# A change to a kernel

A Trainium2 kernel in raw Bass. Each change is traced through the code before it is run; then its result is given, and at the end why.

## The inputs

The reference program's inputs, by name, type and shape:

~~~text
x: float32 [8, 128, 128]
ctx_768: float32 [8, 77, 96]
L0_xattn_q_w: float32 [128, 128]
L0_xattn_q_b: float32 [128]
L0_xattn_kv_w: float32 [96, 256]
L0_xattn_kv_b: float32 [256]
L0_xattn_proj_w: float32 [128, 128]
L0_xattn_proj_b: float32 [128]
L0_ffn_norm_scale: float32 [128]
L0_ffn_wg: float32 [128, 16]
L0_ffn_bg: float32 [16]
L0_ffn_w1: float32 [16, 128, 256]
L0_ffn_b1: float32 [16, 256]
L0_ffn_w2: float32 [16, 128, 128]
L0_ffn_b2: float32 [16, 128]
L1_xattn_Wq: float32 [128, 1024]
L1_xattn_Wk: float32 [96, 1024]
L1_xattn_Wv: float32 [96, 1024]
L1_xattn_Wo: float32 [1024, 128]
L1_xattn_bo: float32 [128]
L1_ffn_Wr: float32 [128, 8]
L1_ffn_br: float32 [8]
L1_ffn_W1: float32 [8, 128, 512]
L1_ffn_b1: float32 [8, 512]
L1_ffn_W2: float32 [8, 512, 128]
L1_ffn_b2: float32 [8, 128]
~~~

## The kernel

This version passes the check below. Parts that the changes do not touch are left out, as marked.

~~~python
from contextlib import ExitStack
import numpy as np
import concourse.bass as bass
from concourse import mybir
ALU = mybir.AluOpType
ACT = mybir.ActivationFunctionType
F32 = mybir.dt.float32
I32 = mybir.dt.int32
U32 = mybir.dt.uint32
AX_X = mybir.AxisListType.X
B = 8
T = 128
D = 128
M = 77
# ... lines 15 to 17 left out
NG = 4
GH = NH // NG
GM = GH * M
E = (16, 8)
TOPK = (4, 1)
CAND = 8
REGION = CAND + 1
TILES = (48, 16)
FF = (128, 512)
WCOL = (2 * 128 + 128 + 2, 512 + 512 + 4)
# ... lines 28 to 34 stand in the diff
C_IOTA = C_ONE + 128
C_HEAD = C_IOTA + 48
C_RB = C_HEAD + 4
# ... lines 38 to 41 left out
def shape_constants():
# ... lines 43 to 49 left out
    c[:, C_RB:C_RB + 16] = np.arange(16) * REGION * 128
    for layer in range(2):
# ... lines 52 to 54 left out
        c[:, o + 1] = REGION * e + t - REGION * E[layer]
# ... lines 56 to 59 left out
def plan_banks():
    job, count = {}, {}
    def use(bank, *what):
        count[bank] = count.get(bank, 0) + 1
# ... lines 64 to 75 left out
    def attention(layer):
        for b in range(B + 3):
# ... lines 78 to 95 left out
            if b < B:
                use("O", "pv", layer, b, 0)
                use("T0", "pT", layer, b, 2)
            if 0 <= b - 2 < B:
                use("M", "logits", layer, b - 2)
            if b < B:
                if layer:
                    use("O", "pv", layer, b, 1)
                use("T1", "pT", layer, b, 3)
# ... lines 105 to 111 left out
    def tables(layer):
        use("O", "count", layer)
        use("O", "pos", layer)
        use("O", "table", layer)
        use("M", "start", layer)
        for n in range(2):
            use(f"T{n}", "gT", layer, n)
# ... lines 119 to 129 stand in the diff
        use(f"S{n % 4}", "k1", n)
        if n == 7:
            tables(0)
    loop(0)
    for n in range(16):
        use(f"S{n % 4}", "v1", n)
    use("M", "xT", 0)
    use("M", "q", 0, 0)
    use("M", "q", 0, 1)
    scores(1, 0)
    attention(1)
# ... lines 141 to 150 stand in the diff
    rows = (REGION * E[0] + 1) * 128
    xs_dram = nc.dram_tensor("dispatched", [rows, D], F32, kind="Internal").ap()
    ys_dram = [nc.dram_tensor(f"expert_out{n}", [TILES[n] * 128, D], F32, kind="Internal").ap() for n in range(2)]
    with ExitStack() as ctx:
        def sb(name, shape, dt=F32):
            return ctx.enter_context(nc.sbuf_tensor(name, shape, dt))
        def sem(name):
            return ctx.enter_context(nc.semaphore(name))
        bank = {n: ctx.enter_context(nc.psum_tensor(f"bank_{n}", [128, 512], F32))
                for n in ("S0", "S1", "S2", "S3", "T0", "T1", "O", "M")}
        filled = {n: sem(f"filled_{n}") for n in bank}
        freed = {n: sem(f"freed_{n}") for n in bank}
        C = sb("C", [128, C_ALL])
        ident = C[:, C_ID:C_ID + 128]
        before = C[:, C_LT:C_LT + 128]
        ones = C[:, C_ONE:C_ONE + 128]
# ... lines 167 to 193 left out
        QT0 = sb("QT0", [128, B * T])
        KX0 = sb("KX0", [128, GH, B * M])
        V0 = sb("V0", [M, B, NH, HD[0] + 1])
        K1 = sb("K1", [128, 8, B * M])
        V1 = sb("V1", [M, B, NH, HD[1] + 1])
# ... lines 199 to 205 stand in the diff
        OS = sb("OS", [128, NH * 64])
        OT = sb("OT", [128, 8, 128])
# ... lines 208 to 237 left out
        table = sb("table", [1, 96], I32)
        region_shift = sb("region_shift", [128, 16])
        red = sb("red", [128, B, 4])
# ... lines 241 to 263 stand in the diff
        zeroed = [sem(f"zeroed{n}") for n in range(REGION)]
        xb_ready = sem("xb_ready")
# ... lines 266 to 280 left out
        ohj_ready = sem("ohj_ready")
        yslot_ready = sem("yslot_ready")
# ... lines 283 to 295 stand in the diff
        def obank(layer, what):
            return "O" if layer else "M"
        def pvbank(layer, g):
            return "M" if layer and g == 2 else "O"
        def pvjob(layer, b, g):
# ... lines 301 to 306 stand in the diff
            xv = x.rearrange("b t d -> t b d")
            sp.dma_start(X[:, 0:4, :], xv[:, 0:4, :]).then_inc(ld_x[0], 16)
            sp.dma_start(X[:, 4:8, :], xv[:, 4:8, :]).then_inc(ld_x[1], 16)
            sp.dma_start(qw_sb[:], q_w).then_inc(ld_a, 16)
            sp.dma_start(qb_sb[:], q_b).then_inc(ld_a, 16)
            sp.dma_start(pb_sb[:], proj_b.partition_broadcast(128)).then_inc(ld_b, 16)
            sp.dma_start(pw_sb[:], proj_w).then_inc(ld_b, 16)
            sp.dma_start(ns_sb[:], norm_s.partition_broadcast(128)).then_inc(ld_b, 16)
            sp.dma_start(wg_sb[:], wg).then_inc(ld_b, 16)
            sp.dma_start(bg_sb[:], bg.partition_broadcast(128)).then_inc(ld_b, 16)
            sp.dma_start(b20_sb[:], b2_0).then_inc(ld_b, 16)
            sp.wait_ge(zero_set, 1)
            xz = xs_dram[0:REGION * E[0] * 128, :].rearrange("(e r p) d -> r p e d", r=REGION, p=128)
            for r in range(REGION):
                sp.dma_start(xz[r], zeros[:, None, :].to_broadcast([128, E[0], D])).then_inc(zeroed[r], 16)
            sp.dma_start(xs_dram[REGION * E[0] * 128:rows, :], zeros[:, :]).then_inc(zeroed[REGION - 1], 16)
            sp.dma_start(Wk_sb[:], Wk).then_inc(ld_c, 16)
            sp.dma_start(Wv_sb[:], Wv).then_inc(ld_c, 16)
            sp.dma_start(Wq_sb[:], Wq).then_inc(ld_c, 16)
            sp.dma_start(Wo_sb[:], Wo).then_inc(ld_c, 16)
            sp.dma_start(bo_sb[:], bo.partition_broadcast(128)).then_inc(ld_c, 16)
            sp.dma_start(Wr_sb[:], Wr).then_inc(ld_c, 16)
# ... lines 329 to 364 stand in the diff
            steps = [0]
            def link(ins):
# ... lines 367 to 372 left out
            def rsqrt_eps(dst, tmp, src, n):
                link(nc.gpsimd.tensor_scalar(tmp, src, EPS, None, ALU.add))
# ... lines 375 to 381 left out
            for b in range(B):
                nc.gpsimd.tensor_tensor(XB[:, b, :], X[:, b, :], pb_sb[:], ALU.add).then_inc(xb_ready, 1)
# ... lines 384 to 392 left out
            def scatter(layer, b):
# ... lines 394 to 396 left out
                for k in range(TOPK[layer]):
                    nc.gpsimd.indirect_dma_start(
                        out=xs_dram, out_offset=bass.IndirectOffsetOnAxis(ap=slot_u[:, b, k:k + 1], axis=0),
                        in_=XN[:, b, :], in_offset=None).then_inc(scattered[layer], 16)
            def gather(layer, b):
                if b >= 2:
                    pool.wait_ge(combined, layer * B + b - 1)
                for k in range(TOPK[layer]):
                    nc.gpsimd.indirect_dma_start(
                        out=G[:, b % 2, k, :], out_offset=None, in_=ys_dram[layer],
                        in_offset=bass.IndirectOffsetOnAxis(ap=yslot[:, b, k:k + 1], axis=0))\
# ... lines 408 to 411 left out
            for b in range(B + 3):
                if 0 <= b - 1 < B:
# ... lines 414 to 438 stand in the diff
            gather(0, 2)
            ln_pow(1)
            for b in range(B + 3):
# ... lines 442 to 444 left out
                    ln_pow(b + 2)
                if 0 <= b - 1 < B:
# ... lines 447 to 454 stand in the diff
        @block.scalar
        def _(act):
# ... lines 457 to 460 left out
            def copy_out(bk, n, dst, src, func=ACT.Copy, **kw):
# ... lines 462 to 469 left out
            copy_out("S0", J("S0", "xT0", 0), XT0[:, 0:512], bank["S0"][:])
            copy_out("S2", J("S2", "q0", 0), QT0[:, 0:512], bank["S2"][:], ACT.Identity, bias=qb_sb[:, 0:1])
            def exps(layer, b, g):
                act.wait_ge(freed[f"S{g}"], J(f"S{g}", "scores", layer, b, g))
                pg = P[:, b % 2, g, :]
                nc.scalar.activation(pg, pg, ACT.Exp, scale=float(HD[layer]) ** -0.5).then_inc(exp_done, 1)
# ... lines 476 to 488 left out
            def q_out(b, n):
                if b >= 2:
                    act.wait_ge(filled["S3"], J("S3", "scores", 1, b - 2, 3))
# ... lines 492 to 536 left out
            def gT_out(layer):
                for n in range(2):
                    bk = f"T{n}"
                    copy_out(bk, J(bk, "gT", layer, n), gfT[0:E[layer], 512 * n:512 * n + 512],
                             bank[bk][0:E[layer], :])
            attention(0)
            for n in range(16):
                bk = f"S{n % 4}"
                c, half = n // 2, n % 2
# ... lines 546 to 578 stand in the diff
                copy_out(bk, J(bk, "v1", n), V1[:, b, 8 * half:8 * half + 8, 0:64],
                         bank[bk][0:M, :].rearrange("p (h d) -> p h d", h=8))
            xT_out(0)
            q_out(0, 0)
# ... lines 583 to 613 stand in the diff
        @block.vector
        def _(dve):
# ... lines 616 to 628 left out
            for n in range(2):
                bk = f"T{n}"
                dve.wait_ge(filled[bk], J(bk, "k0", n))
                for j in range(GH):
                    ins = nc.vector.tensor_scalar(KX0[:, j, 308 * n:308 * n + 308], bank[bk][:, 0:308],
                                                  kvb_sb[:, 0:1], C[:, C_HEAD + j:C_HEAD + j + 1], ALU.add, ALU.mult)
                ins.then_inc(freed[bk], 1)
            for b in range(B):
                dve.wait_ge(ln_rstd, b + 1)
                nc.vector.tensor_scalar(XA[:, b, :], X[:, b, :], mv[:, b, 0:1], rstd[:, b:b + 1],
                                        ALU.subtract, ALU.mult).then_inc(xa_ready, 1)
            dve.wait_ge(filled["S1"], J("S1", "xT0", 1))
            nc.vector.tensor_copy(XT0[:, 512:1024], bank["S1"][:]).then_inc(freed["S1"], 1)
            dve.wait_ge(filled["S3"], J("S3", "q0", 1))
            nc.vector.tensor_scalar(QT0[:, 512:1024], bank["S3"][:], qb_sb[:, 0:1], None, ALU.add)\
                .then_inc(freed["S3"], 1)
            def shift(layer, b, g):
# ... lines 646 to 649 left out
                tb = f"T{g % 2}"
                if b >= 2:
                    dve.wait_ge(filled[tb], J(tb, "pT", layer, b - 2, g))
                elif layer:
                    dve.wait_ge(filled[tb], J(tb, "pT", 0, B - 2 + b, g))
# ... lines 655 to 657 left out
            def pv_out(layer, b, g):
# ... lines 659 to 674 left out
                nc.vector.tensor_tensor(dst, o[:, :, 0:d], recip[:, g, 0:heads, None].to_broadcast([128, heads, d]),
                                        ALU.mult).then_inc(freed[bk], 1)
# ... lines 677 to 686 left out
            def normed(layer, b):
                dve.wait_ge(rt_rstd, layer * B + b + 1)
                if layer == 0:
                    link(nc.vector.tensor_scalar(XF[:, b, :], XR[:, b, :], mv[:, b, 0:1], rstd[:, b:b + 1],
                                                 ALU.subtract, ALU.mult))
                    nc.vector.scalar_tensor_tensor(XN[:, b, :], XF[:, b, :], rrms[:, b:b + 1], ns_sb[:],
                                                   ALU.mult, ALU.mult).then_inc(xn_ready, 1)
                else:
                    nc.vector.tensor_scalar(XN[:, b, :], XR[:, b, :], mv[:, b, 0:1], rstd[:, b:b + 1],
                                            ALU.subtract, ALU.mult).then_inc(xn_ready, 1)
# ... lines 697 to 699 left out
                nc.vector.tensor_tensor(lg[:, 0:e], bank["M"][:, 0:e], br_l[layer][:, 0:e], ALU.add)\
# ... lines 701 to 724 left out
                nc.vector.tensor_tensor(posm[:, 0:e], bank["M"][:, 0:e], C[:, C_RB:C_RB + e], ALU.add)\
# ... lines 726 to 731 left out
            def combine(layer, b):
# ... lines 733 to 735 left out
                per = 16 * k
# ... lines 737 to 748 left out
            def attn_norm(b):
                dve.wait_ge(ln_rstd, B + b + 1)
                nc.vector.tensor_scalar(XA[:, b, :], X2[:, b, :], mv[:, b, 0:1], rstd[:, b:b + 1],
                                        ALU.subtract, ALU.mult).then_inc(xa_ready, 1)
# ... lines 753 to 783 left out
            def tables(layer):
# ... lines 785 to 797 left out
                dve.wait_ge(filled["O"], J("O", "count", layer))
                nc.vector.tensor_tensor(act_c[0:nc_, :], bank["O"][0:nc_, 0:1], C[0:nc_, o:o + 1], ALU.is_gt)\
                    .then_inc(freed["O"], 1)
                dve.wait_ge(freed["O"], J("O", "count", layer))
# ... lines 802 to 804 left out
                nc.vector.tensor_copy(pos_c[0:nc_, :], bank["O"][0:nc_, 0:1]).then_inc(freed["O"], 1)
                dve.wait_ge(freed["O"], J("O", "pos", layer))
                nc.vector.tensor_scalar(ohj[0:nc_, 0:nt], C[0:nc_, C_IOTA:C_IOTA + nt], pos_c[0:nc_, :],
                                        act_c[0:nc_, :], ALU.is_equal, ALU.mult).then_inc(ohj_ready, 1)
                dve.wait_ge(filled["O"], J("O", "table", layer))
                nc.vector.tensor_scalar(table[0:1, 0:nt], bank["O"][0:1, 0:nt], float(REGION * e), None, ALU.add)
                ins = nc.vector.tensor_copy(table[0:1, nt:2 * nt], bank["O"][0:1, nt:2 * nt])
                ins.then_inc(freed["O"], 1)
                dve.wait_ge(freed["O"], J("O", "table", layer))
                dve.wait_ge(filled["M"], J("M", "start", layer))
                nc.vector.tensor_tensor(region_shift[:, 0:e], bank["M"][:, 0:e], C[:, C_RB:C_RB + e], ALU.subtract)\
# ... lines 816 to 824 left out
                nc.vector.tensor_tensor(yslot[:, :, 0:k], red[:, :, 0:k], slot_f[:, :, 0:k], ALU.add)\
                    .then_inc(yslot_ready, 1)
                for b in range(B):
                    ins = nc.vector.tensor_tensor(gfp[:, b, 0:k, 0:e], hot[:, b, 0:k, 0:e],
                                                  gates[:, b, 0:k, None].to_broadcast([128, k, e]), ALU.mult)
                link(ins)
                for b in range(B):
                    ins = nc.vector.tensor_reduce(gf[:, b, 0:e], gfp[:, b, 0:k, 0:e].rearrange("p k e -> p e k"),
                                                  AX_X, ALU.add)
                ins.then_inc(gf_ready, 1)
            def base(layer):
                if layer == 0:
                    link(nc.vector.tensor_tensor(XR[:], XR[:], XF[:], ALU.add))
                for n in range(2):
                    bk = f"T{n}"
                    dve.wait_ge(filled[bk], J(bk, "b2", layer, n))
                    xr = XR[:, 4 * n:4 * n + 4, :]
                    nc.vector.tensor_tensor(xr, bank[bk][:].rearrange("p (b d) -> p b d", b=4), xr, ALU.add)\
                        .then_inc(freed[bk], 1)
                dve.wait_ge(freed["T1"], J("T1", "b2", layer, 1))
# ... lines 845 to 871 stand in the diff
            attn_norm(0)
            attn_norm(1)
# ... lines 874 to 890 stand in the diff
        def _(pe):
            def use(bk, n):
# ... lines 893 to 896 left out
            for n in range(2):
                bk = f"T{n}"
# ... lines 899 to 909 left out
            for n in range(2):
                bk = f"S{n}"
# ... lines 912 to 916 left out
            for n in range(2):
                bk = f"S{2 + n}"
                o = use(bk, J(bk, "q0", n))
                pe.wait_ge(freed[f"S{n}"], J(f"S{n}", "xT0", n))
                nc.tensor.matmul(o[:], qw_sb[:], XT0[:, 512 * n:512 * n + 512], start=True, stop=True)\
                    .then_inc(filled[bk], 1)
            def scores(layer, b):
                if layer == 0 and b == 0:
                    for n in range(2):
                        pe.wait_ge(freed[f"T{n}"], J(f"T{n}", "k0", n))
                        pe.wait_ge(freed[f"S{2 + n}"], J(f"S{2 + n}", "q0", n))
                for g in range(NG):
                    use(f"S{g}", J(f"S{g}", "scores", layer, b, g))
                if layer == 0:
                    for g in range(NG):
                        r = slice(32 * g, 32 * g + 32)
                        nc.tensor.matmul(bank[f"S{g}"][:, 0:GM], QT0[r, T * b:T * b + T],
                                         KX0[r, :, M * b:M * b + M], start=True, stop=True)\
                            .then_inc(filled[f"S{g}"], 1)
                else:
                    pe.wait_ge(freed["M"], J("M", "q", b, 1))
                    if b == 0:
                        for n in range(4):
                            pe.wait_ge(freed[f"S{n}"], J(f"S{n}", "k1", 12 + n))
# ... lines 941 to 948 left out
            def probsT(layer, b, g):
                bk = f"T{g % 2}"
                o = use(bk, J(bk, "pT", layer, b, g))
                pe.wait_ge(exp_done, S_OFF[layer] + NG * b + g + 1)
# ... lines 953 to 955 left out
            def pv(layer, b, g):
# ... lines 957 to 962 left out
                if layer == 1 and b == 0 and g == 0:
                    for m in range(4):
                        pe.wait_ge(freed[f"S{m}"], J(f"S{m}", "v1", 12 + m))
                tb = f"T{g % 2}"
                pe.wait_ge(freed[tb], J(tb, "pT", layer, b, g))
# ... lines 968 to 976 left out
            def outT(layer, b, n):
                bk = obank(layer, "oT")
                o = use(bk, J(bk, "oT", layer, b, n))
                if layer:
# ... lines 981 to 983 left out
                    for c in range(4):
                        cc = 4 * n + c
# ... lines 986 to 1002 left out
            def xnT(layer, b):
                o = use("M", J("M", "xnT", layer, b))
                pe.wait_ge(xn_ready, layer * B + b + 1)
                nc.tensor.transpose(o[:, 0:128], XN[:, b, :], ident).then_inc(filled["M"], 1)
# ... lines 1007 to 1009 left out
                nc.tensor.matmul(o[:, 0:e], XNT[:], wr_l[layer][:], start=True, stop=True).then_inc(filled["M"], 1)
# ... lines 1011 to 1018 left out
            def xT(b):
                o = use("M", J("M", "xT", b))
                pe.wait_ge(xa_ready, B + b + 1)
                nc.tensor.transpose(o[:, 0:128], XA[:, b, :], ident).then_inc(filled["M"], 1)
            def q(b, n):
                o = use("M", J("M", "q", b, n))
                pe.wait_ge(freed["M"], J("M", "xT", b))
                for c in range(4):
                    cc = 4 * n + c
# ... lines 1028 to 1062 left out
            def tables(layer):
# ... lines 1064 to 1083 left out
                for m in range(2):
                    ps = use(f"T{m}", J(f"T{m}", "gT", layer, m))
                    pe.wait_ge(gf_ready, layer + 1)
                    for c in range(4):
                        ins = nc.tensor.transpose(ps[0:e, 128 * c:128 * c + 128], gf[:, 4 * m + c, 0:e], ident)
                    ins.then_inc(filled[f"T{m}"], 1)
                for m in range(2):
                    ps = use(f"T{m}", J(f"T{m}", "b2", layer, m))
# ... lines 1092 to 1095 left out
                    ins.then_inc(filled[f"T{m}"], 1)
# ... lines 1097 to 1099 left out
            for n in range(16):
                bk = f"S{n % 4}"
                c, half = n // 2, n % 2
                o = use(bk, J(bk, "k1", n))
                nc.tensor.matmul(o[:, 0:308], Wk_sb[:, 128 * c:128 * c + 128], ctx_sb[:, 308 * half:308 * half + 308],
# ... lines 1105 to 1138 stand in the diff
                o = use(bk, J(bk, "v1", n))
                nc.tensor.matmul(o[0:M, :], ctx_sb[:, M * b:M * b + M], Wv_sb[:, 512 * half:512 * half + 512],
                                 start=True, stop=True).then_inc(filled[bk], 1)
            xT(0)
            q(0, 0)
            q(0, 1)
# ... lines 1145 to 1182 stand in the diff
def kernel(x, ctx_768, L0_xattn_q_w, L0_xattn_q_b, L0_xattn_kv_w, L0_xattn_kv_b, L0_xattn_proj_w, L0_xattn_proj_b,
           L0_ffn_norm_scale, L0_ffn_wg, L0_ffn_bg, L0_ffn_w1, L0_ffn_b1, L0_ffn_w2, L0_ffn_b2,
           L1_xattn_Wq, L1_xattn_Wk, L1_xattn_Wv, L1_xattn_Wo, L1_xattn_bo,
# ... lines 1186 to 1190 left out
    w1, b1 = a(L0_ffn_w1), a(L0_ffn_b1)
    pack0 = np.concatenate([w1[:, :, 0::2], w1[:, :, 1::2], a(L0_ffn_w2), b1[:, 0::2, None], b1[:, 1::2, None]], axis=2)
    W2 = a(L1_ffn_W2).reshape(8, 4, 128, 128).transpose(0, 2, 1, 3).reshape(8, 128, 512)
    pack1 = np.concatenate([a(L1_ffn_W1), W2, a(L1_ffn_b1).reshape(8, 4, 128).transpose(0, 2, 1)], axis=2)
    arrays = {
        "x": a(x),
        "ctxT": a(ctx_768).reshape(B * M, DC).T,
# ... lines 1198 to 1201 left out
        "kv_b": a(L0_xattn_kv_b).reshape(2, 128).T,
# ... lines 1203 to 1227 left out
~~~

## The check

Each version is built for the chip and then run in the instruction-level simulator with its race detector on. The run must end, and the outputs must be finite and agree with the reference within bounds. A version can fail by a data race, a semaphore race, a deadlock, NaN or inf, wrong values, a read of memory that it has not written, or a refusal by the build. The simulator fills memory that was never written with NaN and refuses most reads of bytes that still belong to an earlier tile.

## Change 1, to the kernel above

~~~diff
--- before.py
+++ after.py
@@ -28,7 +28,10 @@
 EPS = 1e-5
 LIMIT = 7.0
 ALPHA = 1.702
-UNROLL = (4, 2)
+UNIT = (2, 1)
+DEPTH = 4
+TURNS = tuple(TILES[n] // (UNIT[n] * DEPTH) for n in range(2))
+LAG_H, LAG_HS, LAG_Y = 1, 2, (3, 2)
 C_ID = 0
 C_LT = C_ID + 128
 C_ONE = C_LT + 128
@@ -119,11 +122,9 @@
         for n in range(2):
             use(f"T{n}", "b2", layer, n)
     def loop(layer):
-        turns = TILES[layer] // UNROLL[layer]
-        for bank, per in LOOP_USES[layer].items():
-            count[bank] = count.get(bank, 0)
+        for bank, per in LOOP_USES.items():
             job[(bank, "loop", layer)] = count[bank]
-            count[bank] += per * turns
+            count[bank] += per * TURNS[layer]
     scores(0, 0)
     attention(0)
     for n in range(16):
@@ -141,10 +142,7 @@
     tables(1)
     loop(1)
     return job
-LOOP_USES = (
-    {"T0": 1, "T1": 1, "S0": 1, "S1": 1, "S2": 1, "S3": 1, "O": 1, "M": 1},
-    {"T0": 1, "T1": 1, "S0": 1, "S1": 1, "S2": 1, "S3": 1, "O": 1, "M": 1},
-)
+LOOP_USES = {"T0": 2, "T1": 2, "S0": 1, "S1": 1, "S2": 1, "S3": 1, "O": 2, "M": 2}
 def build(nc, x, ctxT, cst, q_w, q_b, kv_w, kv_b, proj_w, proj_b, norm_s, wg, bg, wp0, b2_0,
           Wq, Wk, Wv, Wo, bo, Wr, br, wp1, b2_1, out):
     job = plan_banks()
@@ -199,7 +197,8 @@
         XT1 = sb("XT1", [128, 128])
         QT1 = sb("QT1", [128, 2, 8, 128])
         XT0 = QT1[:, 0, :, :].rearrange("p c t -> p (c t)")
-        P = sb("P", [128, 2, NG, GM])
+        scratch = sb("scratch", [128, 2 * NG * GM])
+        P = scratch[:].rearrange("p (s g c) -> p s g c", s=2, g=NG)
         PT = sb("PT", [M, NG, GH * 128])
         negmax = sb("negmax", [128, NG, GH])
         recip = sb("recip", [128, NG, NH])
@@ -241,23 +240,20 @@
         yslot = sb("yslot", [128, B, 4], U32)
         gfT = sb("gfT", [16, B * 128])
         G = sb("G", [128, 2, 4, 128])
-        w0 = sb("w0", [128, 4, WCOL[0]])
-        w1 = sb("w1", [128, 2, WCOL[1]])
-        xin = sb("xin", [128, 4, 128])
+        wring = sb("wring", [128, DEPTH * max(UNIT[n] * WCOL[n] for n in range(2))])
+        w0 = wring[:, 0:DEPTH * UNIT[0] * WCOL[0]].rearrange("p (u c) -> p u c", c=WCOL[0])
+        w1 = wring[:, 0:DEPTH * UNIT[1] * WCOL[1]].rearrange("p (u c) -> p u c", c=WCOL[1])
+        xin = sb("xin", [128, 8, 128])
         xeT = sb("xeT", [128, 4, 128])
-        ha = sb("ha", [128, 4, 128])
-        hb = sb("hb", [128, 4, 128])
-        th = sb("th", [128, 4, 128])
-        hu = sb("hu", [128, 4, 128])
-        hs = sb("hs", [128, 4, 128])
+        ha, hb, th, hu = (scratch[:, 512 * n:512 * n + 512].rearrange("p (u t) -> p u t", u=4) for n in range(4))
+        hs = sb("hs", [128, 8, 128])
         h1 = (ha, hb)
-        yo = sb("yo", [128, 4, 128])
+        yo = sb("yo", [128, 8, 128])
         ld_x = [sem(f"ld_x{n}") for n in range(2)]
         ld_a = sem("ld_a")
         ld_b = sem("ld_b")
         ld_c = sem("ld_c")
         dve_step = sem("dve_step")
-        act_step = sem("act_step")
         pool_step = sem("pool_step")
         ones_v = sem("ones_v")
         zero_set = sem("zero_set")
@@ -283,13 +279,13 @@
         base_ready = sem("base_ready")
         gathered = [sem(f"gathered{n}") for n in range(2)]
         combined = sem("combined")
-        x_in = [[sem(f"x_in{n}_{u}") for u in range(UNROLL[n])] for n in range(2)]
-        w_in = [[sem(f"w_in{n}_{u}") for u in range(UNROLL[n])] for n in range(2)]
+        x_in = [[sem(f"x_in{n}_{q}") for q in range(DEPTH)] for n in range(2)]
+        w_in = [[sem(f"w_in{n}_{q}") for q in range(DEPTH)] for n in range(2)]
         bias_up = sem("bias_up")
         th_ready = sem("th_ready")
         hs_ready = sem("hs_ready")
-        y_out = [sem(f"y_out{n}") for n in range(2)]
-        y_copied = [sem(f"y_copied{n}") for n in range(2)]
+        y_out = [[sem(f"y_out{n}_{half}") for half in range(2)] for n in range(2)]
+        hu_ready = sem("hu_ready")
         out_done = sem("out_done")
         def J(b, *what):
             return job[(b, *what)]
@@ -301,6 +297,28 @@
             bk = pvbank(layer, g)
             return bk, J(bk, "pv", layer, b, g if layer else 0)
         S_OFF = (0, B * NG)
+        def tbank(q):
+            return f"T{q % 2}"
+        def hbank(q):
+            return f"S{q}"
+        def ybank(q):
+            return ("O", "M")[q % 2]
+        def unit_use(bk, layer, i, d, q):
+            per = LOOP_USES[bk]
+            return i * per + (J(bk, "loop", layer) + per * d + (q // 2 if per == 2 else 0) + 1)
+        def expert_loop(engine, step, layer, deepest):
+            for p in range(DEPTH):
+                step(0, p, True, False)
+            with engine.Fori(1, TURNS[layer]) as i:
+                for p in range(DEPTH):
+                    step(i, p, False, False)
+            for p in range(deepest):
+                step(TURNS[layer], p, False, True)
+        def at(p, lag, first, last):
+            d, q = (p - lag) // DEPTH, (p - lag) % DEPTH
+            if first and d < 0 or last and d >= 0:
+                return None
+            return d, q
         block = ctx.enter_context(nc.Block())
         @block.sync
         def _(sp):
@@ -329,36 +347,25 @@
             sp.dma_start(br_sb[:], br.partition_broadcast(128)).then_inc(ld_c, 16)
             sp.dma_start(b21_sb[:], b2_1).then_inc(ld_c, 16)
             for layer in range(2):
-                U = UNROLL[layer]
-                turns = TILES[layer] // U
-                wp, wbuf = ((wp0, w0), (wp1, w1))[layer]
                 sp.wait_ge(freed["O"], J("O", "table", layer))
                 sp.wait_ge(scattered[layer], 16 * B * TOPK[layer])
                 sp.wait_ge(zeroed[REGION - 1], 32)
-                lb = [J(f"T{u // 2}", "loop", layer) for u in range(U)] if layer == 0 else [J(f"T{u}", "loop", 1) for u in range(U)]
-                def turn(i, first):
-                    for u in range(U):
-                        j = i * U + u
-                        tb = f"T{u // 2}" if layer == 0 else f"T{u}"
-                        row = sp.value_load(table[0:1, bass.ds(j, 1)], min_val=0, max_val=REGION * E[layer])
-                        row = sp.snap(row * 128)
-                        own_weights = layer == 1 or u % 2 == 1
-                        if own_weights:
-                            ex = sp.value_load(table[0:1, bass.ds(j + TILES[layer], 1)], min_val=0, max_val=E[layer] - 1)
-                        if not first:
-                            sp.wait_ge(filled[tb], i + J(tb, "loop", layer))
-                        sp.dma_start(xin[:, u, :], xs_dram[bass.ds(row, 128), :]).then_inc(x_in[layer][u], 16)
-                        if own_weights:
-                            if not first:
-                                yb = ("O", "M")[u // 2] if layer == 0 else ("O", "M")[u]
-                                sp.wait_ge(filled[yb], i + J(yb, "loop", layer))
-                            sp.dma_start(wbuf[:, u, :], wp[bass.ds(ex, 1), :, :].rearrange("e p n -> p (e n)"))\
-                                .then_inc(w_in[layer][u], 16)
-                turn(0, True)
-                with sp.Fori(1, turns) as i:
-                    turn(i, False)
+                unit = UNIT[layer]
+                def load_x(i, p, first, last):
+                    rows_at = []
+                    for u in range(unit):
+                        row = sp.value_load(table[0:1, bass.ds((i * DEPTH + p) * unit + u, 1)],
+                                            min_val=0, max_val=REGION * E[layer])
+                        rows_at.append(sp.snap(row * 128))
+                    if not first:
+                        sp.wait_ge(filled[tbank(p)], unit_use(tbank(p), layer, i, -1, p))
+                    for u in range(unit):
+                        sp.dma_start(xin[:, unit * p + u, :], xs_dram[bass.ds(rows_at[u], 128), :])\
+                            .then_inc(x_in[layer][p], 16)
+                expert_loop(sp, load_x, layer, 0)
             for n in range(2):
-                sp.wait_ge(y_out[n], 16 * (TILES[n] // UNROLL[n]))
+                for half in range(2):
+                    sp.wait_ge(y_out[n][half], 16 * TURNS[n])
             sp.wait_ge(out_done, 16 * B)
         @block.gpsimd
         def _(pool):
@@ -414,25 +421,32 @@
                     route_rstd(0, b - 1)
                 if 0 <= b - 3 < B:
                     scatter(0, b - 3)
+            def load_w(layer):
+                unit = UNIT[layer]
+                wp, wbuf = ((wp0, w0), (wp1, w1))[layer]
+                def step(i, p, first, last):
+                    if not last:
+                        experts = [pool.value_load(table[0:1, bass.ds((i * DEPTH + p) * unit + u + TILES[layer], 1)],
+                                                   min_val=0, max_val=E[layer] - 1) for u in range(unit)]
+                        if not first:
+                            pool.wait_ge(filled[ybank(p)], unit_use(ybank(p), layer, i, -1, p))
+                        for u in range(unit):
+                            pool.dma_start(wbuf[:, unit * p + u, :],
+                                           wp[bass.ds(experts[u], 1), :, :].rearrange("e p n -> p (e n)"))\
+                                .then_inc(w_in[layer][p], 16)
+                    if layer == 0:
+                        where = at(p, 2, first, last)
+                        if where:
+                            d, q = where
+                            pool.wait_ge(w_in[0][q], 32 * i + 32 * (d + 1))
+                            nc.gpsimd.tensor_tensor(w0[:, 2 * q:2 * q + 2, 385], w0[:, 2 * q:2 * q + 2, 385],
+                                                    ones[:, 0:2], ALU.add).then_inc(bias_up, 1)
+                return step
             pool.wait_ge(freed["O"], J("O", "table", 0))
-            def turn(i, first):
-                for u in (0, 2):
-                    j = i * UNROLL[0] + u
-                    ex = pool.value_load(table[0:1, bass.ds(j + TILES[0], 1)], min_val=0, max_val=E[0] - 1)
-                    if not first:
-                        yb = ("O", "M")[u // 2]
-                        pool.wait_ge(filled[yb], i + J(yb, "loop", 0))
-                    pool.dma_start(w0[:, u, :], wp0[bass.ds(ex, 1), :, :].rearrange("e p n -> p (e n)"))\
-                        .then_inc(w_in[0][u], 16)
-                for u in range(UNROLL[0]):
-                    pool.wait_ge(w_in[0][u], i * 16 + 16)
-                    nc.gpsimd.tensor_tensor(w0[:, u, 385:386], w0[:, u, 385:386], ones[:, 0:1], ALU.add)\
-                        .then_inc(bias_up, 1)
-            turn(0, True)
-            with pool.Fori(1, TILES[0] // UNROLL[0]) as i:
-                turn(i, False)
+            expert_loop(pool, load_w(0), 0, 2)
             pool.wait_ge(yslot_ready, 1)
-            pool.wait_ge(y_out[0], 16 * (TILES[0] // UNROLL[0]))
+            for half in range(2):
+                pool.wait_ge(y_out[0][half], 16 * TURNS[0])
             gather(0, 0)
             gather(0, 1)
             ln_pow(0)
@@ -447,8 +461,11 @@
                     route_rstd(1, b - 1)
                 if 0 <= b - 3 < B:
                     scatter(1, b - 3)
+            pool.wait_ge(freed["O"], J("O", "table", 1))
+            expert_loop(pool, load_w(1), 1, 0)
             pool.wait_ge(yslot_ready, 2)
-            pool.wait_ge(y_out[1], 16 * (TILES[1] // UNROLL[1]))
+            for half in range(2):
+                pool.wait_ge(y_out[1][half], 16 * TURNS[1])
             pool.wait_ge(combined, B)
             for b in range(B):
                 gather(1, b)
@@ -546,33 +563,46 @@
                 copy_out(bk, J(bk, "k1", n), K1[:, c, 308 * half:308 * half + 308], bank[bk][:, 0:308])
                 if n == 7:
                     gT_out(0)
-            def turn0(i):
-                for q in range(2):
-                    tb, yb = f"T{q}", ("O", "M")[q]
-                    s2 = slice(2 * q, 2 * q + 2)
-                    act.wait_ge(filled[tb], i + 1 + J(tb, "loop", 0))
-                    nc.scalar.activation(xeT[:, s2, :], bank[tb][:, 0:256].rearrange("p (u t) -> p u t", u=2),
-                                         ACT.Copy).then_inc(freed[tb], 1)
-                for q in range(2):
-                    s2 = slice(2 * q, 2 * q + 2)
-                    for u in (2 * q, 2 * q + 1):
-                        act.wait_ge(freed[f"S{u}"], i + 1 + J(f"S{u}", "loop", 0))
-                    nc.scalar.activation(th[:, s2, :], ha[:, s2, :], ACT.Tanh, scale=ALPHA / 2).then_inc(th_ready, 1)
-                for q in range(2):
-                    yb = ("O", "M")[q]
-                    s2 = slice(2 * q, 2 * q + 2)
-                    act.wait_ge(filled[yb], i + 1 + J(yb, "loop", 0))
-                    nc.scalar.activation(yo[:, s2, :], bank[yb][:, 0:256].rearrange("p (u t) -> p u t", u=2),
-                                         ACT.Copy, scale=0.5).then_inc(freed[yb], 1)
-                for q in range(2):
-                    yb = ("O", "M")[q]
-                    act.wait_ge(freed[yb], i + 1 + J(yb, "loop", 0))
-                act.dma_start(ys_dram[0][bass.ds(i * 512, 512), :].rearrange("(u p) d -> p u d", p=128),
-                              yo[:, :, :]).then_inc(y_out[0], 16)
-                act.wait_ge(y_out[0], 16 * i + 16)
-            turn0(0)
-            with act.Fori(1, TILES[0] // UNROLL[0]) as i:
-                turn0(i)
+            def expert_steps(layer):
+                unit = UNIT[layer]
+                w = 128 * unit
+                def step(i, p, first, last):
+                    if not last:
+                        if not first or p >= 2:
+                            d, q = (p - 2) // DEPTH, (p - 2) % DEPTH
+                            act.wait_ge(filled[hbank(q)], unit_use(hbank(q), layer, i, d, q))
+                        tb = tbank(p)
+                        act.wait_ge(filled[tb], unit_use(tb, layer, i, 0, p))
+                        x0 = unit * (p % 2)
+                        nc.scalar.activation(xeT[:, x0:x0 + unit, :],
+                                             bank[tb][:, 0:w].rearrange("p (u t) -> p u t", u=unit), ACT.Copy)\
+                            .then_inc(freed[tb], 1)
+                    where = at(p, LAG_H, first, last)
+                    if layer == 0 and where:
+                        d, q = where
+                        s2 = slice(2 * (q % 2), 2 * (q % 2) + 2)
+                        act.wait_ge(freed[hbank(q)], unit_use(hbank(q), 0, i, d, q))
+                        nc.scalar.activation(th[:, s2, :], ha[:, s2, :], ACT.Tanh, scale=ALPHA / 2)\
+                            .then_inc(th_ready, 1)
+                    where = at(p, LAG_Y[layer], first, last)
+                    if where:
+                        d, q = where
+                        yb, half = ybank(q), q // 2
+                        if q % 2 == 0 and (d == 0 and not first or last):
+                            act.wait_ge(y_out[layer][half], 16 * i + 16 * d)
+                        act.wait_ge(filled[yb], unit_use(yb, layer, i, d, q))
+                        nc.scalar.activation(yo[:, unit * q:unit * q + unit, :],
+                                             bank[yb][:, 0:w].rearrange("p (u t) -> p u t", u=unit),
+                                             ACT.Copy, scale=(0.5, 1.0)[layer]).then_inc(freed[yb], 1)
+                        if q % 2 == 1:
+                            for r in (q - 1, q):
+                                act.wait_ge(freed[ybank(r)], unit_use(ybank(r), layer, i, d, r))
+                            act.dma_start(
+                                ys_dram[layer][bass.ds(i * (4 * w) + (4 * d + 2 * half) * w, 2 * w), :]
+                                .rearrange("(u p) d -> p u d", p=128),
+                                yo[:, 2 * half * unit:2 * (half + 1) * unit, :]).then_inc(y_out[layer][half], 16)
+                return step
+            expert_loop(act, expert_steps(0), 0, LAG_Y[0])
             for n in range(16):
                 bk = f"S{n % 4}"
                 b, half = n // 2, n % 2
@@ -583,31 +613,7 @@
             q_out(0, 1)
             attention(1)
             gT_out(1)
-            def turn1(i):
-                for u in range(2):
-                    tb = f"T{u}"
-                    act.wait_ge(filled[tb], i + 1 + J(tb, "loop", 1))
-                    nc.scalar.activation(xeT[:, u, :], bank[tb][:, 0:128], ACT.Copy).then_inc(freed[tb], 1)
-                for u in range(2):
-                    hbk = f"S{2 * u}"
-                    act.wait_ge(filled[hbk], i + 1 + J(hbk, "loop", 1))
-                    for c in range(2):
-                        ins = nc.scalar.activation(h1[u][:, c, :], bank[hbk][:, 128 * c:128 * c + 128], ACT.Relu,
-                                                   bias=w1[:, u, 1024 + c:1025 + c])
-                    ins.then_inc(freed[hbk], 1)
-                for u in range(2):
-                    yb = ("O", "M")[u]
-                    act.wait_ge(filled[yb], i + 1 + J(yb, "loop", 1))
-                    nc.scalar.activation(yo[:, u, :], bank[yb][:, 0:128], ACT.Copy).then_inc(freed[yb], 1)
-                for u in range(2):
-                    yb = ("O", "M")[u]
-                    act.wait_ge(freed[yb], i + 1 + J(yb, "loop", 1))
-                act.dma_start(ys_dram[1][bass.ds(i * 256, 256), :].rearrange("(u p) d -> p u d", p=128),
-                              yo[:, 0:2, :]).then_inc(y_out[1], 16)
-                act.wait_ge(y_out[1], 16 * i + 16)
-            turn1(0)
-            with act.Fori(1, TILES[1] // UNROLL[1]) as i:
-                turn1(i)
+            expert_loop(act, expert_steps(1), 1, LAG_Y[1])
             for b in range(B):
                 act.wait_ge(combined, B + b + 1)
                 act.dma_start(out[b], X[:, b, :]).then_inc(out_done, 16)
@@ -845,27 +851,42 @@
             attention(0)
             tables(0)
             base(0)
-            def turn0(i):
-                for u in range(4):
-                    hbk = f"S{u}"
-                    n = i + 1 + J(hbk, "loop", 0)
-                    dve.wait_ge(filled[hbk], n)
-                    dve.wait_ge(bias_up, 4 * i + u + 1)
-                    nc.vector.tensor_scalar(ha[:, u, :], bank[hbk][:, 0:128], w0[:, u, 384:385], LIMIT, ALU.add, ALU.min)
-                    nc.vector.tensor_scalar(hb[:, u, :], bank[hbk][:, 128:256], w0[:, u, 385:386], LIMIT + 1.0,
-                                            ALU.add, ALU.min).then_inc(freed[hbk], 1)
-                    dve.wait_ge(freed[hbk], n)
-                for q in range(2):
-                    s2 = slice(2 * q, 2 * q + 2)
-                    dve.wait_ge(th_ready, 2 * i + q + 1)
-                    nc.vector.scalar_tensor_tensor(hu[:, s2, :], th[:, s2, :], 1.0, ha[:, s2, :], ALU.add, ALU.mult)\
-                        .then_inc(y_copied[0], 1)
-                    dve.wait_ge(y_copied[0], 2 * i + q + 1)
-                    nc.vector.scalar_tensor_tensor(hs[:, s2, :], hb[:, s2, :], 1.0 - LIMIT, hu[:, s2, :],
-                                                   ALU.max, ALU.mult).then_inc(hs_ready, 1)
-            turn0(0)
-            with dve.Fori(1, TILES[0] // UNROLL[0]) as i:
-                turn0(i)
+            def expert_steps(layer):
+                def step(i, p, first, last):
+                    where = at(p, LAG_H, first, last)
+                    if where:
+                        d, q = where
+                        hbk = hbank(q)
+                        n = unit_use(hbk, layer, i, d, q)
+                        dve.wait_ge(filled[hbk], n)
+                        if layer == 0:
+                            dve.wait_ge(bias_up, DEPTH * i + DEPTH * d + q + 1)
+                            if not first or p > LAG_HS:
+                                dve.wait_ge(hs_ready, DEPTH * i + DEPTH * d + q - 1)
+                            for u in range(2):
+                                v, wt = 2 * (q % 2) + u, 2 * q + u
+                                nc.vector.tensor_scalar(ha[:, v, :], bank[hbk][:, 256 * u:256 * u + 128],
+                                                        w0[:, wt, 384:385], LIMIT, ALU.add, ALU.min)
+                                ins = nc.vector.tensor_scalar(hb[:, v, :], bank[hbk][:, 256 * u + 128:256 * u + 256],
+                                                              w0[:, wt, 385:386], LIMIT + 1.0, ALU.add, ALU.min)
+                        else:
+                            for c in range(4):
+                                ins = nc.vector.tensor_scalar(h1[q % 2][:, c, :], bank[hbk][:, 128 * c:128 * c + 128],
+                                                              w1[:, q, 1024 + c:1025 + c], 0.0, ALU.add, ALU.max)
+                        ins.then_inc(freed[hbk], 1)
+                    where = at(p, LAG_HS, first, last)
+                    if layer == 0 and where:
+                        d, q = where
+                        s2 = slice(2 * (q % 2), 2 * (q % 2) + 2)
+                        number = DEPTH * i + DEPTH * d + q + 1
+                        dve.wait_ge(th_ready, number)
+                        nc.vector.scalar_tensor_tensor(hu[:, s2, :], th[:, s2, :], 1.0, ha[:, s2, :],
+                                                       ALU.add, ALU.mult).then_inc(hu_ready, 1)
+                        dve.wait_ge(hu_ready, number)
+                        nc.vector.scalar_tensor_tensor(hs[:, 2 * q:2 * q + 2, :], hb[:, s2, :], 1.0 - LIMIT,
+                                                       hu[:, s2, :], ALU.max, ALU.mult).then_inc(hs_ready, 1)
+                return step
+            expert_loop(dve, expert_steps(0), 0, LAG_HS)
             dve.wait_ge(ld_c, LD_C)
             combine(0, 0)
             combine(0, 1)
@@ -874,17 +895,7 @@
             attention(1)
             tables(1)
             base(1)
-            def turn1(i):
-                for u in range(2):
-                    hbk = f"S{2 * u + 1}"
-                    dve.wait_ge(filled[hbk], i + 1 + J(hbk, "loop", 1))
-                    for c in range(2):
-                        ins = nc.vector.tensor_scalar(h1[u][:, 2 + c, :], bank[hbk][:, 128 * c:128 * c + 128],
-                                                      w1[:, u, 1026 + c:1027 + c], 0.0, ALU.add, ALU.max)
-                    ins.then_inc(freed[hbk], 1)
-            turn1(0)
-            with dve.Fori(1, TILES[1] // UNROLL[1]) as i:
-                turn1(i)
+            expert_loop(dve, expert_steps(1), 1, LAG_H)
             for b in range(B):
                 combine(1, b)
         @block.tensor
@@ -1105,34 +1116,49 @@
                                  start=True, stop=True).then_inc(filled[bk], 1)
                 if n == 7:
                     tables(0)
-            def turn0(i, first):
-                for p in range(2):
-                    tb = f"T{p}"
-                    pe.wait_ge(freed[tb], i + J(tb, "loop", 0))
-                    for u in (2 * p, 2 * p + 1):
-                        pe.wait_ge(x_in[0][u], 16 * i + 16)
-                        ins = nc.tensor.transpose(bank[tb][:, 128 * (u % 2):128 * (u % 2) + 128], xin[:, u, :], ident)
-                    ins.then_inc(filled[tb], 1)
-                for u in range(4):
-                    hbk, tb = f"S{u}", f"T{u // 2}"
-                    if u % 2 == 0:
-                        pe.wait_ge(freed[tb], i + 1 + J(tb, "loop", 0))
-                    pe.wait_ge(freed[hbk], i + J(hbk, "loop", 0))
-                    pe.wait_ge(w_in[0][u], 16 * i + 16)
-                    nc.tensor.matmul(bank[hbk][:, 0:128], w0[:, u, 0:128], xeT[:, u, :], start=True, stop=True)
-                    nc.tensor.matmul(bank[hbk][:, 128:256], w0[:, u, 128:256], xeT[:, u, :], start=True, stop=True)\
-                        .then_inc(filled[hbk], 1)
-                for p in range(2):
-                    yb = ("O", "M")[p]
-                    pe.wait_ge(freed[yb], i + J(yb, "loop", 0))
-                    pe.wait_ge(hs_ready, 2 * i + p + 1)
-                    for u in (2 * p, 2 * p + 1):
-                        ins = nc.tensor.matmul(bank[yb][:, 128 * (u % 2):128 * (u % 2) + 128], hs[:, u, :],
-                                               w0[:, u, 256:384], start=True, stop=True)
-                    ins.then_inc(filled[yb], 1)
-            turn0(0, True)
-            with pe.Fori(1, TILES[0] // UNROLL[0]) as i:
-                turn0(i, False)
+            def expert_steps(layer):
+                unit = UNIT[layer]
+                def step(i, p, first, last):
+                    if not last:
+                        tb = tbank(p)
+                        pe.wait_ge(freed[tb], unit_use(tb, layer, i, 0, p) - 1)
+                        pe.wait_ge(x_in[layer][p], 16 * unit * i + 16 * unit)
+                        for u in range(unit):
+                            ins = nc.tensor.transpose(bank[tb][:, 128 * u:128 * u + 128], xin[:, unit * p + u, :], ident)
+                        ins.then_inc(filled[tb], 1)
+                    where = at(p, LAG_H, first, last)
+                    if where:
+                        d, q = where
+                        tb, hbk = tbank(q), hbank(q)
+                        pe.wait_ge(freed[tb], unit_use(tb, layer, i, d, q))
+                        pe.wait_ge(freed[hbk], unit_use(hbk, layer, i, d, q) - 1)
+                        pe.wait_ge(w_in[layer][q], 16 * unit * i + 16 * unit * (d + 1))
+                        wbuf = (w0, w1)[layer]
+                        for c in range(4):
+                            u, half = (c // 2, c % 2) if layer == 0 else (0, c)
+                            ins = nc.tensor.matmul(bank[hbk][:, 128 * c:128 * c + 128],
+                                                   wbuf[:, unit * q + u, 128 * half:128 * half + 128],
+                                                   xeT[:, unit * (q % 2) + u, :], start=True, stop=True)
+                        ins.then_inc(filled[hbk], 1)
+                    where = at(p, LAG_Y[layer], first, last)
+                    if where:
+                        d, q = where
+                        yb = ybank(q)
+                        pe.wait_ge(freed[yb], unit_use(yb, layer, i, d, q) - 1)
+                        if layer == 0:
+                            pe.wait_ge(hs_ready, DEPTH * i + DEPTH * d + q + 1)
+                            for u in range(2):
+                                ins = nc.tensor.matmul(bank[yb][:, 128 * u:128 * u + 128], hs[:, 2 * q + u, :],
+                                                       w0[:, 2 * q + u, 256:384], start=True, stop=True)
+                        else:
+                            pe.wait_ge(freed[hbank(q)], unit_use(hbank(q), 1, i, d, q))
+                            for c in range(4):
+                                ins = nc.tensor.matmul(bank[yb][:, 0:128], h1[q % 2][:, c, :],
+                                                       w1[:, q, 512 + 128 * c:640 + 128 * c],
+                                                       start=(c == 0), stop=(c == 3))
+                        ins.then_inc(filled[yb], 1)
+                return step
+            expert_loop(pe, expert_steps(0), 0, LAG_Y[0])
             for n in range(16):
                 bk = f"S{n % 4}"
                 b, half = n // 2, n % 2
@@ -1145,38 +1171,7 @@
             scores(1, 0)
             attention(1)
             tables(1)
-            def turn1(i):
-                for u in range(2):
-                    tb = f"T{u}"
-                    pe.wait_ge(freed[tb], i + J(tb, "loop", 1))
-                    pe.wait_ge(x_in[1][u], 16 * i + 16)
-                    nc.tensor.transpose(bank[tb][:, 0:128], xin[:, u, :], ident).then_inc(filled[tb], 1)
-                for u in range(2):
-                    tb = f"T{u}"
-                    pe.wait_ge(freed[tb], i + 1 + J(tb, "loop", 1))
-                    pe.wait_ge(w_in[1][u], 16 * i + 16)
-                    for half in range(2):
-                        hbk = f"S{2 * u + half}"
-                        pe.wait_ge(freed[hbk], i + J(hbk, "loop", 1))
-                        for c in range(2):
-                            cc = 2 * half + c
-                            ins = nc.tensor.matmul(bank[hbk][:, 128 * c:128 * c + 128],
-                                                   w1[:, u, 128 * cc:128 * cc + 128], xeT[:, u, :],
-                                                   start=True, stop=True)
-                        ins.then_inc(filled[hbk], 1)
-                for u in range(2):
-                    yb = ("O", "M")[u]
-                    pe.wait_ge(freed[yb], i + J(yb, "loop", 1))
-                    for half in range(2):
-                        hbk = f"S{2 * u + half}"
-                        pe.wait_ge(freed[hbk], i + 1 + J(hbk, "loop", 1))
-                    for c in range(4):
-                        ins = nc.tensor.matmul(bank[yb][:, 0:128], h1[u][:, c, :],
-                                               w1[:, u, 512 + 128 * c:640 + 128 * c], start=(c == 0), stop=(c == 3))
-                    ins.then_inc(filled[yb], 1)
-            turn1(0)
-            with pe.Fori(1, TILES[1] // UNROLL[1]) as i:
-                turn1(i)
+            expert_loop(pe, expert_steps(1), 1, LAG_Y[1])
 LD_A = 16 * 6
 LD_B = 16 * 6
 LD_C = 16 * 8
~~~

### Trace

1. Hunks in order.
 - Constants: `UNIT=(2,1)`, `DEPTH=4`, `TURNS=(6,4)`, `LAG_H=1`, `LAG_HS=2`, `LAG_Y=(3,2)`.
 - `plan_banks` and `LOOP_USES`: T0, T1, O, M get 2 uses a turn, S0 to S3 get 1.
 - `scratch` now backs `P` and `ha, hb, th, hu`. `wring` backs `w0` and `w1`. `xin`, `hs`, `yo` grow to 8 slots.
 - Semaphores: `x_in`, `w_in` per slot, `y_out` per half, `hu_ready` added, `act_step` and `y_copied` removed.
 - Helpers `tbank`, `hbank`, `ybank`, `unit_use`, `expert_loop`, `at`.
 - SP loads only x. Pool loads all weights and adds 1 to column 385.
 - ACT: xeT copy, tanh, y copy, y store. DVE: h, hu, hs, and the whole layer-1 relu. PE: transpose, h, y, skewed.

2. Space. Old floats per partition: w0 1544, w1 2056, xin 512, xeT 512, five 512 tiles 2560, yo 512, P 2·4·308 = 2464, in all 10160. New: wring 4·1028 = 4112, xin 1024, xeT 512, scratch 2464, hs 1024, yo 1024, again 10160. The four views of scratch end at 2048, below 2464. w0 needs 3088 of 4112. No growth.

3. Bank numbers. `unit_use` for T0, slot 2, turn 0 gives J+2; slot 0 of turn 1 gives 2+J+1 = J+3. For S2 at i=1, d=-1: 1+J-1+1 = J+1, the turn-0 use. Totals 2·6 and 1·6 match `per * TURNS[layer]`. Epilogues: layer-0 PE and ACT run p=0..2 with lag 3 and so cover q=1,2,3; DVE and Pool run p=0,1 with lag 2 and cover q=2,3; layer 1 with lag 2 covers q=2,3 and DVE with lag 1 covers q=3. All units are covered once.

4. Input side. SP refills `xin` slot p after `filled[tbank(p)]` reaches the use of turn i-1, so the transpose has read it. Layer 0 posts 32 per slot and turn on `x_in[0][p]`, and PE waits for `16 * unit * i + 16 * unit` = 32i+32, the full sum of both DMAs. The next pair is not issued until that wait has passed. Closed.

5. Weights. Can Pool overwrite a slot in use? Unit s waits for y(s-4). PE has then read all its columns, and y(s-4) followed `hs_ready`, so DVE has read columns 384 and 385. In layer 1, y waits for `freed[hbank(q)]`, so the relu biases have been read. Pool's bias add waits for 32i+32(d+1): unit 0 wants 32, unit 3 at i=1, p=1 wants 32. `w0[:, 2q:2q+2, 385]` and `ones[:, 0:2]` are both [128,2] in SBUF. The layer-1 view of `wring` is first written after Pool's wait on `freed["O"]` for table 1, behind all layer-0 readers. Closed.

6. Does the skew cycle? Pool step s waits for y(s-4) and then adds the bias of s-2. y(s-4) needs hs(s-4), for which DVE must first pass h(s-3), whose bias comes at Pool step s-1. PE reaches y(s-4) at its step s-1, after h(s-2), which needs raw weights, the xeT copy of ACT step s-2 and its S bank freed by DVE after h(s-6). ACT reaches that copy after th(s-4), with bias s-4 already done. Every need points backwards, so no cycle.

7. Scratch in layer 0. DVE writes ha, hb for s after `hs_ready` ≥ s-1, so hs(s-2) is complete, and th(s-2) with it. First turn: s=0 and 1 skip, s=2 (p=3) waits for 1; s=3 (i=1, p=0) waits for 2. ACT writes th(s) after `freed[hbank(q)]`, which follows that same DVE wait. hu is read only after `hu_ready`. The read of ha and hb after their write passes through freed, ACT and `th_ready`. PE's last probability transposes precede `filled[S]` of the loop, so P is free. Layer-1 attention writes P after the gathers, which depend on stores of y, hence on the finished DVE work. Closed.

8. xeT, hs, h1. ACT copies unit s after filled h(s-2), so the two xeT halves are safe. hs has four unit slots; h(s) filled at PE step s+1 lies behind y(s-3), so y(s-4) is past. h1[s%2] in layer 1: filled h(s) comes at PE step s+1, y(s-2) at step s. The Trainium skill states that matmuls complete in program order. Closed.

9. yo. ACT writes `yo[:, unit * q:unit * q + unit, :]`, and after odd q a DMA reads `yo[:, 2 * half * unit:2 * (half + 1) * unit, :]` and increments `y_out[layer][half]`. Is that read finished before the half is rewritten? The guard is `if q % 2 == 0 and (d == 0 and not first or last)`. Layer 0, lag 3: p=0 gives d=-1, q=1; p=1 gives d=-1, q=2; p=2 gives d=-1, q=3; p=3 gives d=0, q=0.
 - Half 0: q=0 has d=0, so turn i waits for `y_out[0][0]` ≥ 16i. At i=1 that is 16, the store of turn 0. Covered.
 - Half 1: q=2 is met only with d=-1. In the Fori body `last` is False and `d == 0` is False, so the wait is not emitted at all.

10. By hand for half 1. At i=1, p=1 and p=2, ACT writes yo slots 4:6 and 6:8 for turn 0 and issues the store on `y_out[0][1]`. At i=2, p=1 it writes yo[:, 4:6] for turn 1. It waits there for `filled[tbank(1)]`, `filled[hbank(3)]`, `freed` of S0, and `filled["O"]`. Does one of them carry the store's completion? Those come from PE and DVE, and no engine waits on `y_out[0][1]` inside the loop; Pool and SP wait only after it. The previous wait on `y_out[0][0]` ≥ 16, at i=1, p=3, concerns the half-0 store. The Trainium skill says DMA completion is not FIFO per issuing engine, and that only the completion semaphore shows it. So nothing orders the SBUF read with the rewrite. It repeats for i=3, 4 and 5. The epilogue waits for 16·6-16 = 80, but only before the last rewrite.

11. Layer 1, lag 2: q=2 is met at p=0 with d=-1, again without a wait, and q=0 at p=2 with d=0 has one. The same gap exists there, met later.

12. Remaining checks. Store rows in layer 0: i·1024+(4d+2·half)·256; i=1, d=-1, half 1 gives 512, and 512 rows; the last reaches row 6144 = 48·128. Final waits of 16·6 and 16·4 match the number of stores per half. Since each half sends 16 per turn, the full counts are right and nothing hangs.

13. Weighing. The bank counts, rings, aliases and cross-engine order close. One fault remains, present on every turn of the Fori from i=2: an ACT write of `yo` half 1 against the previous store's read. In time the store may well be finished by then, so values could come out right, but the order is absent from the program and a race detector that goes by ordering meets it in layer 0. Forecast: a data race in SBUF on `yo`.

Verdict before the run: it fails with a data race (chance of passing: 10 in 100).

### Result

The version failed with a data race.

~~~text
RaceCondition: Single-core race (core 0)
WRITE(yo) without proper synchronization with prior op READ(yo) that updates y_out0_1 to 16, but this WRITE only waited on y_out0_1 >= 0. The prior op is SDMA packets on HWDGE queue of Activation (qActDynamicHW) engines 0,1,2,3,4,5,6,7,8,9,10,11,12,13,14,15 (#5 on engine 0).
Prior Instruction I-1898 : ACT DMACopy out=[dt.float32@expert_out0_set:R[Activation_tmp_1896][[128, 128], [16384, 4], [1, 128]], R64[Activation_bcreg1_lo:Activation_bcreg1_hi]] in=[dt.float32@yo_set+512:[[1024, 128], [128, 4], [1, 128]], R64[Activation_bcreg1_lo:Activation_bcreg1_hi]] queue=qActDynamicHW mode=Copy oob_is_err=True cce_op=AluOpType.bypass single_packet=False ant_dge_precooked=True  update:S[y_out0_1]+=16
Current Instruction I-1878 : ACT Activation wait:S[filled_O]>=R[Activation_tmp_1875] out=[dt.float32@yo_set+512:[[1024, 128], [1, 256]]] in=[dt.float32@bank_O_set:[[512, 128], [1, 256]], 0, 0.5, 0] func=ActivationFunctionType.Copy  update:S[freed_O]++1
~~~

## Trying a fix

Steps 9 and 10 of the trace found this fault: `Current Instruction I-1878` rewrites `yo` half 1, waiting for `filled_O`, while `Prior Instruction I-1898` still reads it under `y_out0_1`. The guard must cover d=-1 too; step 11 names the same gap in layer 1, cured by the same line.

~~~diff
--- before.py
+++ after.py
@@ -589,5 +589,5 @@
                         d, q = where
                         yb, half = ybank(q), q // 2
-                        if q % 2 == 0 and (d == 0 and not first or last):
+                        if q % 2 == 0 and not first:
                             act.wait_ge(y_out[layer][half], 16 * i + 16 * d)
                         act.wait_ge(filled[yb], unit_use(yb, layer, i, d, q))
~~~

At every q=0 or q=2 outside the first turn, ACT now waits for 16·(i+d), exactly the earlier stores of that half. At i=1, d=-1 the wait is for 0; the epilogue keeps 80 in layer 0 and 48 in layer 1. Those stores were issued earlier by ACT, so no cycle arises, and later stores follow the wait. The small risks are one more register-valued wait in the loop body and a fault hidden behind the first. Chance of passing: 89 in 100.

The patched version passed the check.

The run confirms that the ordering fault is gone in the simulator; the patched version was not run on a chip. The patch cures it: each half of `yo` is rewritten only after its own previous store has finished, and no part of the change is given up. The wait for 0 at i=1, d=-1 adds no order. The same line serves layer 1, and no other printed place needs mending.

## Why change 1 failed

The deciding rule comes from the Trainium skill's page on DMA: completion is not FIFO per issuing engine, and only the full increment shows that a transfer is over. Before the change, `act.wait_ge(y_out[0], 16 * i + 16)` and its layer-1 twin right after each store protected `yo`. On a chip, a slow store could read the next turn's outputs and write wrong rows to `expert_out0`; how often is not run.

The trace in hindsight. The forecast was right, and by the real cause. Steps 9 and 10 decided it. Recounted: the 10160 floats before and after, the thresholds 16i and 80, the store row 512 and the end at 6144 all hold, as do the bias thresholds of step 5 and the first-turn exemptions of step 7. The failing run reported the layer-0 pair alone. Layer 1 (step 11) has the same gap, which no run reported; the patched version closes it with the same guard, since q=2 there waits for 0, 16, 32 and 48. The result leaves open whether a chip's timing would show wrong values.

To carry over. When a software-pipelined loop guards buffer reuse by a condition on the turn offset, tabulate the offset for every slot at each lag and check that before each rewrite of a buffer whose store may be in flight, some wait, the slot's own or an earlier one that covers it, orders the store's completion before the rewrite.
